# A change to a kernel

A Trainium2 kernel in Tile. Each change is traced through the code before it is run; then its result is given, and at the end why.

## The inputs

From the reference program:

~~~python
kernel_name = 'mk_hybrid_d1_jaxref_r8_52dbc0'
~~~

The reference program's inputs, by name, type and shape:

~~~text
L0_attn_a_x: float32 [4, 1024, 128]
L0_attn_a_Wq: float32 [128, 128]
L0_attn_a_Wk: float32 [128, 128]
L0_attn_a_Wv: float32 [128, 128]
L0_attn_a_Wo: float32 [128, 128]
L0_attn_b_ln_g: float32 [128]
L0_attn_b_ln_b: float32 [128]
L0_attn_b_W_in: float32 [128, 512]
L0_attn_b_conv_w: float32 [256, 4]
L0_attn_b_conv_b: float32 [256]
L0_attn_b_W_xp: float32 [256, 40]
L0_attn_b_W_dt: float32 [8, 256]
L0_attn_b_b_dt: float32 [256]
L0_attn_b_A_log: float32 [256, 16]
L0_attn_b_D_param: float32 [256]
L0_attn_b_W_out: float32 [256, 128]
L0_attn_b_res_scale: float32 [1]
L0_ffn_k0: bool [256, 512]
L0_ffn_k1: bool [512, 512]
L0_ffn_k2: bool [512, 128]
L0_ffn_s0: float32 []
L0_ffn_s1: float32 []
L0_ffn_s2: float32 []
~~~

## The kernel

This version passes the check below.

~~~python
from contextlib import ExitStack, contextmanager
from itertools import chain
import concourse.bass as bass
import concourse.tile as tile
from concourse import bass_utils, mybir
from concourse._compat import with_exitstack
F32 = mybir.dt.float32
BF16 = mybir.dt.bfloat16
I32 = mybir.dt.int32
U8 = mybir.dt.uint8
F32R = mybir.dt.float32r
AF = mybir.ActivationFunctionType
ALU = mybir.AluOpType
AX = mybir.AxisListType
PSUM = bass.MemoryType.PSUM
P = 128
B, T, C = 4, 1024, 128
NP = B // 2
R = 64
NT = T // R
H, HD = 16, 8
W = 32
SCALE = HD**-0.5
NEG = -1.0e30
EPS = 1e-5
FF = 512
E, N, DC, DR = 256, 16, 4, 8
NH = E // P
CH = 512
@with_exitstack
def hybrid_kernel(ctx: ExitStack, tc: tile.TileContext, x, Wq, Wk, Wv, Wo, ln_g, ln_b, W_in, conv_w,
                  conv_b, W_xp, W_dt, b_dt, A_log, D_param, W_out, res_scale, k0, k1, k2, s0, s1, s2, out):
    nc = tc.nc
    keep = []
    class InOrder:
        def __init__(self, engine):
            self.engine = engine
        def __getattr__(self, name):
            def issue(*args, **kwargs):
                ins = getattr(self.engine, name)(*args, **kwargs)
                return tc.keep_in_program_order(ins) if keep else ins
            return issue
    ve, te, sc, gp = (InOrder(e) for e in (nc.vector, nc.tensor, nc.scalar, nc.gpsimd))
    const = ctx.enter_context(tc.tile_pool(name="const", bufs=1))
    xpool = ctx.enter_context(tc.tile_pool(name="xpool", bufs=1))
    small = ctx.enter_context(tc.tile_pool(name="small", bufs=4))
    dram = ctx.enter_context(tc.tile_pool(name="dram", bufs=1, space=bass.MemoryType.DRAM))
    pools = []
    def bank(name):
        return pools[-1].tile([P, CH], F32, tag="ps", name=name)
    @contextmanager
    def banks(n):
        with tc.tile_pool(name=f"psum{len(pools)}", bufs=n, space=PSUM) as pool:
            pools.append(pool)
            yield
            pools.pop()
    xs = []
    for bp in range(NP):
        t = xpool.tile([P, NT, C], F32, tag=f"x{bp}", name=f"x{bp}")
        xs.append(t)
    def load_x(bp, cs, second):
        for c in cs:
            for b2 in range(2):
                (second if b2 else nc.sync).dma_start(
                    xs[bp][b2 * R : (b2 + 1) * R, 4 * c : 4 * c + 4, :],
                    x[2 * bp + b2].rearrange("(m r) c -> r m c", r=R)[:, 4 * c : 4 * c + 4, :],
                )
    ident = const.tile([P, P], F32, name="ident")
    prev_mask = const.tile([P, W], I32, name="prev_mask")
    own_t = const.tile([P, W], F32, name="own_t")
    prev_t = const.tile([P, W], F32, name="prev_t")
    k0s = const.tile([P, 2, FF], U8, name="k0s")
    k1s = const.tile([P, 4, FF], U8, name="k1s")
    k2s = const.tile([P, 4, C], U8, name="k2s")
    scal = const.tile([P, 4], F32, name="scal")
    def load_mlp():
        for t, k in ((k0s, k0), (k1s, k1), (k2s, k2)):
            nc.sync.dma_start(t, k.rearrange("(i p) f -> p i f", p=P))
        for i, s in enumerate((s0, s1, s2, res_scale)):
            nc.sync.dma_start(scal[:, i : i + 1], s.partition_broadcast(P))
    def tables():
        with tc.tile_pool(name="setup", bufs=1) as setup:
            row = setup.tile([P, P], I32, name="row")
            gp.iota(row, pattern=[[0, P]], base=0, channel_multiplier=1)
            col = setup.tile([P, P], I32, name="col")
            gp.iota(col, pattern=[[1, P]], base=0, channel_multiplier=0)
            ve.tensor_tensor(ident, row, col, ALU.is_equal)
            row31 = row
            ve.tensor_single_scalar(row31, row, 31, op=ALU.bitwise_and)
            ve.tensor_tensor(prev_mask, col[:, :W], row31[:, :W], ALU.is_gt)
            ve.tensor_tensor(own_t, col[:, :W], row31[:, :W], ALU.is_ge)
            ve.tensor_tensor(prev_t, row31[:, :W], col[:, :W], ALU.is_gt)
            ve.tensor_copy(spread_ids[:, 0], row31[:, :N])
            ve.tensor_copy(spread_ids[:, 1], col[:, N : 2 * N])
    spread_ids = const.tile([P, 2, N], I32, name="spread_ids")
    neg = const.tile([P, 1], F32, name="neg")
    nc.gpsimd.memset(neg, NEG)
    warm = const.tile([P, 1], F32, name="warm")
    minus_half = const.tile([P, 8], F32, name="minus_half")
    nc.gpsimd.memset(minus_half, -0.5)
    one_t = const.tile([P, 1], F32, name="one_t")
    nc.gpsimd.memset(one_t, 1.0)
    def ln_sums(src, name):
        n = src.shape[1]
        st = small.tile([P, n, 6], F32, tag="st", name=f"st_{name}")
        mv = small.tile([P, n, 2], F32, tag="mv", name=f"mv_{name}")
        for i in range(n):
            if i % 2 == 0:
                yield Piece(ve=0.9)
            ve.bn_stats(st[:, i, :], src[:, i, :])
            ve.bn_aggr(mv[:, i, :], st[:, i, :])
        return mv
    def ln_stats(src, name):
        n = src.shape[1]
        mv = yield from ln_sums(src, name)
        yield Piece(gp=1.7)
        rs = small.tile([P, 2, n], F32, tag="rs", name=f"rs_{name}")
        gp.tensor_scalar_add(rs[:, 0], mv[:, :, 1], EPS)
        gp.tensor_tensor(rs[:, 0], rs[:, 0], minus_half[:, :n], ALU.pow)
        gp.tensor_scalar_mul(rs[:, 1], mv[:, :, 0], -1.0)
        gp.tensor_mul(rs[:, 1], rs[:, 1], rs[:, 0])
        yield Piece()
        return rs
    def ln_apply(dst, src, scale, bias):
        for i in range(src.shape[1]):
            sc.activation(
                dst[:, i, :], src[:, i, :], AF.Identity, bias=bias[:, i : i + 1], scale=scale[:, i : i + 1]
            )
    def attention(actx):
        wp = actx.enter_context(tc.tile_pool(name="attw", bufs=1))
        ap2 = actx.enter_context(tc.tile_pool(name="att2", bufs=2))
        ap3 = actx.enter_context(tc.tile_pool(name="att3", bufs=3))
        pw = actx.enter_context(tc.tile_pool(name="attps", bufs=1, space=PSUM))
        pr = actx.enter_context(tc.tile_pool(name="attpr", bufs=5, space=PSUM))
        tiles = [(bp, m) for bp in range(NP) for m in range(NT)]
        HB = H // 2
        def spare(name):
            return pr.tile([P, CH], F32, tag="pr", name=name)
        kxs = [wp.tile([P, 4, HB, P], F32, name=f"kx{i}") for i in range(2)]
        VQ = W + 4
        vbs = [wp.tile([P, 16, 4, VQ], F32, name=f"vb{i}") for i in range(2)]
        wqkv = wp.tile([P, 3, C], F32, name="wqkv")
        woT = wp.tile([P, C], F32, name="woT")
        wsrc = ap3.tile([P, 4, C], F32, name="wsrc", tag="prod")
        load_x(0, (0,), nc.scalar)
        for i, w in enumerate((Wq, Wk, Wv, Wo)):
            (nc.sync if i % 2 else nc.scalar).dma_start(wsrc[:, i], w)
        sc.activation(warm, neg, AF.Exp)
        load_x(0, range(1, NT // 4), nc.sync)
        load_x(1, range(NT // 4), nc.sync)
        tables()
        def weights_in():
            wt = spare("wt")
            for i in range(4):
                te.transpose(wt[:, i * C : (i + 1) * C], wsrc[:, i], ident)
            sc.copy(wqkv.rearrange("p i c -> p (i c)"), wt[:, : 3 * C])
            sc.copy(woT, wt[:, 3 * C :])
        norms, sums = {}, {}
        def stats(cc, tiles_of=range(4)):
            bp, c = divmod(cc, NT // 4)
            if cc not in sums:
                sums[cc] = small.tile([P, 4, 2], F32, tag="mva", name=f"mva{cc}", bufs=2)
            mv = sums[cc]
            for i in tiles_of:
                st = small.tile([P, 6], F32, tag="sta", name=f"sta{cc}_{i}", bufs=2)
                ve.bn_stats(st, xs[bp][:, 4 * c + i, :])
                ve.bn_aggr(mv[:, i, :], st)
        def scales(cc):
            mv = sums.pop(cc)
            rs = norms[cc] = small.tile([P, 2, 4], F32, tag="rsa", name=f"rsa{cc}", bufs=2)
            gp.tensor_scalar_add(rs[:, 0], mv[:, :, 1], EPS)
            gp.tensor_tensor(rs[:, 0], rs[:, 0], minus_half[:, :4], ALU.pow)
            gp.tensor_scalar_mul(rs[:, 1], mv[:, :, 0], -1.0)
            gp.tensor_mul(rs[:, 1], rs[:, 1], rs[:, 0])
        gp.memset(kxs[0], 0.0)
        for cc in range(2):
            stats(cc)
            scales(cc)
        gp.memset(kxs[1], 0.0)
        for t in vbs:
            gp.memset(t, 0.0)
            for a in range(4):
                gp.memset(t[a * W : (a + 1) * W, :, :, W + a : W + a + 1], 1.0)
        kv = [ap2.tile([P, NT, 2 * C], F32, name=f"kv{bp}", tag="kv") for bp in range(NP)]
        vS = [ap2.tile([P, C, NT], F32, name=f"vS{bp}", tag="vS") for bp in range(NP)]
        prep = {}
        def prep_steps(cc):
            bp, c = divmod(cc, NT // 4)
            yield
            xn = ap2.tile([P, 4, C], F32, name=f"xn{cc}", tag="xn")
            rs = norms.pop(cc)
            for i in range(4):
                sc.activation(
                    xn[:, i, :], xs[bp][:, 4 * c + i, :], AF.Identity, bias=rs[:, 1, i : i + 1],
                    scale=rs[:, 0, i : i + 1],
                )
            yield
            tp = spare(f"tp{cc}")
            for i in range(4):
                te.transpose(tp[:, i * P : (i + 1) * P], xn[:, i, :], ident)
            yield
            xnT = ap2.tile([P, CH], F32, name=f"xnT{cc}", tag="xnT")
            sc.copy(xnT, tp)
            yield
            pq, pk = spare(f"pq{cc}"), spare(f"pk{cc}")
            te.matmul(pk, wqkv[:, 1, :], xnT, start=True, stop=True)
            te.matmul(pq, wqkv[:, 0, :], xnT, start=True, stop=True)
            def project(i):
                pn = spare(f"pn{cc}_{i}")
                te.matmul(
                    pn[:, : 3 * C], xnT[:, i * P : (i + 1) * P], wqkv.rearrange("p i c -> p (i c)"),
                    start=True, stop=True,
                )
                return pn
            qs = ap2.tile([P, 4, C], F32, name=f"qs{cc}", tag="qs")
            def keep_rows(i, pn):
                m = 4 * c + i
                sc.copy(qs[:, i], pn[:, :C])
                sc.copy(kv[bp][:, m], pn[:, C : 3 * C])
                sc.copy(vS[bp][:, :, m], pn[:, 2 * C : 3 * C])
            yield
            kT = ap2.tile([P, CH], F32, name=f"kT{cc}", tag="kT")
            sc.copy(kT, pk)
            kx = kxs[cc % 2]
            queues = ((nc.sync, nc.scalar, nc.gpsimd), (nc.sync, nc.gpsimd))[cc] if cc < 2 else (nc.sync,)
            for h in range(H):
                rows = slice(h * HD, (h + 1) * HD)
                queues[h % len(queues)].dma_start(
                    kx[rows, :, h % HB, :], kT[rows, :].rearrange("p (t x) -> p t x", t=4)
                )
            qT = ap2.tile([P, CH], F32, name=f"qT{cc}", tag="qT")
            sc.copy(qT, pq)
            for i0 in (0, 2):
                yield
                pn = project(i0), project(i0 + 1)
                yield
                keep_rows(i0, pn[0])
                keep_rows(i0 + 1, pn[1])
            vd = dram.tile([4, P, C], F32, name=f"vd{cc}")
            nc.sync.dma_start(vd.rearrange("t p c -> p t c"), kv[bp][:, 4 * c : 4 * c + 4, C:])
            vr = ap2.tile([P, 16, C], F32, name=f"vr{cc}", tag="vr")
            for a in range(4):
                nc.sync.dma_start(
                    vr[a * W : (a + 1) * W], vd.rearrange("t (g k) c -> k (t g) c", k=W)
                )
            prep[cc] = qT, kx, qs, vr
        S, E, prods, prodv, ew, psum, outs = ({} for _ in range(7))
        def scores(i):
            bp, m = tiles[i]
            qT, kx, _, _ = prep[i // 4]
            q0 = i % 4 * P
            before_tile = prep[(i - 1) // 4][1][:, (i - 1) % 4] if m else None
            ps = psum["s", i] = pw.tile([P, H, 2, W], F32, name=f"ps{i}", tag="ps")
            for g in range(4):
                rows = slice(g * W, (g + 1) * W)
                for hf in range(2):
                    ch = slice(hf * 64, hf * 64 + 64)
                    heads = slice(hf * HB, (hf + 1) * HB)
                    q = qT[ch, q0 + g * W : q0 + (g + 1) * W]
                    te.matmul(
                        ps[rows, heads, 0, :], q, kx[ch, i % 4, :, g * W : (g + 1) * W], start=True, stop=True
                    )
                    if g % 2:
                        before = kx[ch, i % 4, :, (g - 1) * W : g * W]
                    elif m:
                        before = before_tile[ch, :, (g + 1) * W : (g + 2) * W]
                    else:
                        continue
                    te.matmul(ps[rows, heads, 1, :], q, before, start=True, stop=True)
            S[i] = ap2.tile([P, H, W + NT - 1], F32, name=f"S{i}", tag="S")
        def keep_scores(i):
            sc.copy(S[i][:, :, :W], psum["s", i][:, :, 0, :])
        def product(i):
            bp, m = tiles[i]
            if m:
                prods[i] = ap3.tile([P, NT - 1, C], F32, name=f"prod{i}", tag="prod")
                gp.tensor_tensor(
                    prods[i][:, :m], kv[bp][:, :m, :C],
                    prep[i // 4][2][:, i % 4 : i % 4 + 1, :].to_broadcast([P, m, C]), ALU.mult,
                )
        def scores_before(i):
            bp, m = tiles[i]
            ps, s = psum.pop(("s", i)), S[i]
            if m:
                ve.copy_predicated(
                    s[:, :, :W], prev_mask.unsqueeze(1).to_broadcast([P, H, W]), ps[:, :, 1, :]
                )
            else:
                for g in range(4):
                    rows = slice(g * W, (g + 1) * W)
                    data = ps[rows, :, 1, :] if g % 2 else neg[rows].unsqueeze(2).to_broadcast([W, H, W])
                    ve.copy_predicated(
                        s[rows, :, :W], prev_mask[rows].unsqueeze(1).to_broadcast([W, H, W]), data
                    )
        def softmax_scores(i):
            bp, m = tiles[i]
            n = W + m
            s = S[i]
            if m:
                ve.tensor_reduce(
                    s[:, :, W:n].rearrange("p h m -> p m h"),
                    prods.pop(i)[:, :m].rearrange("p m (h d) -> p m h d", h=H), AX.X, ALU.add,
                )
            mx = pw.tile([P, H], F32, name=f"mx{i}", tag="mx")
            ve.tensor_reduce(mx, s[:, :, :n], AX.X, ALU.max)
            ve.tensor_tensor(s[:, :, :n], s[:, :, :n], mx.unsqueeze(2).to_broadcast([P, H, n]), ALU.subtract)
        def softmax_exp(i):
            m = tiles[i][1]
            e = ap3.tile([P, H * (W + NT - 1)], F32, name=f"E{i}", tag="E")
            E[i] = e[:, : H * W], e[:, H * W : H * (W + m)].rearrange("p (h m) -> p h m", h=H)
            s = S.pop(i)
            sc.activation(
                E[i][0].rearrange("p (h k) -> p h k", h=H), s[:, :, :W], AF.Exp, scale=SCALE
            )
            if m:
                sc.activation(E[i][1], s[:, :, W : W + m], AF.Exp, scale=SCALE)
        def strided_products(i):
            bp, m = tiles[i]
            if m:
                prodv[i] = ap3.tile([P, C, NT - 1], F32, name=f"prodv{i}", tag="prod")
                gp.tensor_tensor(
                    prodv[i][:, :, :m].rearrange("p (h d) m -> p h d m", h=H),
                    vS[bp][:, :, :m].rearrange("p (h d) m -> p h d m", h=H),
                    E[i][1].unsqueeze(2).to_broadcast([P, H, HD, m]), ALU.mult,
                )
        def strided(i):
            bp, m = tiles[i]
            sums_of = outs[i] = ap2.tile([P, 4, VQ], F32, name=f"or{i}", tag="or")
            if not m:
                gp.memset(sums_of, 0.0)
            else:
                ve.tensor_reduce(
                    sums_of[:, :, :W], prodv.pop(i)[:, :, :m].rearrange("p (j c) m -> p j c m", j=4), AX.X, ALU.add
                )
                ve.tensor_reduce(
                    sums_of[:, :, W:], E[i][1].rearrange("p (j a) m -> p j a m", j=4), AX.X, ALU.add
                )
        def weights(i):
            e = E[i][0]
            pt = psum["t", i] = spare(f"pt{i}")
            for j in range(4):
                te.transpose(pt[:, j * P : (j + 1) * P], e[:, j * P : (j + 1) * P], ident)
        def weights_own(i):
            eo = ap2.tile([P, 16, W], F32, name=f"eo{i}", tag="eo")
            pt3 = psum["t", i].rearrange("p (a q) -> p a q", q=W)
            ve.tensor_tensor(eo, pt3, own_t.unsqueeze(1).to_broadcast([P, 16, W]), ALU.mult)
            ep = ap2.tile([P, 16, W], F32, name=f"ep{i}", tag="ep")
            ew[i] = eo, ep
        def weights_all(i):
            sc.copy(ew[i][1].rearrange("p a q -> p (a q)"), psum.pop(("t", i)))
        def weights_before(i):
            eo, ep = ew[i]
            gp.tensor_sub(ep, ep, eo)
        def spread_values(cc, heads):
            vr = prep[cc][3]
            for a in heads:
                rows = slice(a * W, (a + 1) * W)
                src = vr[rows].rearrange("k g (j a d) -> k (g j) a d", j=4, d=HD)
                dst = vbs[cc % 2][rows].rearrange("k g j c -> k (g j) c")[:, :, :W]
                dst = dst.rearrange("k j (a d) -> k j a d", d=HD)
                sc.copy(dst[:, :, a], src[:, :, a])
        def values(i):
            bp, m = tiles[i]
            eo, ep = (t.rearrange("p (j g) q -> p j g q", g=4) for t in ew.pop(i))
            def value(g, j):
                k, g = divmod(4 * i + g, 16)
                return vbs[k % 2][:, g, j]
            pa = spare(f"pa{i}")[:, : 4 * VQ]
            psum["a", i] = pa.rearrange("p (j c) -> p j c", j=4)
            te.matmul(
                pa, ident, outs.pop(i).rearrange("p j c -> p (j c)"), start=True, stop=False, skip_group_check=True
            )
            for j in range(4):
                for g in range(4):
                    te.matmul(
                        pa[g * W : (g + 1) * W, j * VQ : (j + 1) * VQ], eo[:, j, g], value(g, j),
                        start=False, stop=False, skip_group_check=True,
                    )
            for j in range(4):
                for g in range(4):
                    if g % 2 or m:
                        te.matmul(
                            pa[g * W : (g + 1) * W, j * VQ : (j + 1) * VQ], ep[:, j, g], value(g - 1 if g % 2 else g - 3, j),
                            start=False, stop=j == 3, skip_group_check=True,
                        )
        def divide(i):
            pa = psum.pop(("a", i))
            rden = small.tile([P, 4, 4], F32, name=f"rden{i}", tag="rden", bufs=2)
            ve.reciprocal(rden, pa[:, :, W:])
            o = outs[i] = ap2.tile([P, C], F32, name=f"o{i}", tag="o")
            ve.tensor_tensor(
                o.rearrange("p (j a d) -> p j a d", j=4, a=4),
                pa[:, :, :W].rearrange("p j (a d) -> p j a d", a=4),
                rden.unsqueeze(3).to_broadcast([P, 4, 4, HD]), ALU.mult,
            )
        def turn_out(i):
            psum["o", i] = spare(f"po{i}")
            te.transpose(psum["o", i][:, :P], outs.pop(i), ident)
        def keep_out(i):
            outs[i] = ap2.tile([P, P], F32, name=f"oT{i}", tag="oT")
            sc.copy(outs[i], psum.pop(("o", i))[:, :P])
        def project_out(i):
            psum["y", i] = spare(f"py{i}")
            te.matmul(psum["y", i][:, :C], outs.pop(i), woT, start=True, stop=True)
        def residual(i):
            bp, m = tiles[i]
            ve.tensor_add(xs[bp][:, m, :], xs[bp][:, m, :], psum.pop(("y", i))[:, :C])
        LEAD = 7
        starts = {(cc if cc < 2 else 4 * cc) - LEAD: cc for cc in range(len(tiles) // 4)}
        preps = []
        last = len(tiles)
        for i in range(-LEAD, last + 5):
            def at(k, stage):
                if 0 <= i + k < last:
                    stage(i + k)
            if i == -LEAD:
                weights_in()
            if i == 0:
                load_mlp()
            at(-1, strided_products)
            at(1, product)
            at(-2, weights)
            at(0, scores_before)
            at(-4, divide)
            at(-2, strided)
            at(-2, weights_own)
            at(-2, weights_all)
            at(-2, weights_before)
            at(-5, project_out)
            at(-5, residual)
            at(1, scores)
            at(1, keep_scores)
            at(0, softmax_scores)
            at(0, softmax_exp)
            if i in starts:
                preps.append(prep_steps(starts[i]))
            for p in preps:
                next(p, None)
            at(-4, turn_out)
            at(-3, values)
            at(-4, keep_out)
            for p in preps:
                next(p, None)
            cc, step = divmod(i + LEAD, 4)
            if cc + 2 < last // 4:
                stats(cc + 2, range(step, step + 1))
                if step == 3:
                    scales(cc + 2)
            cc, step = divmod(i + 1, 4)
            if 0 <= cc < last // 4:
                spread_values(cc, range(step, step + 1))
    with ExitStack() as actx:
        keep.append(True)
        attention(actx)
        keep.clear()
    class Piece:
        def __init__(self, banks=0, evict=False, same=False, ready=None, urgent=False, **us):
            self.banks, self.us, self.evict, self.same, self.ready = banks, us, evict, same, ready
            self.urgent = urgent
        def hurries(self):
            return self.urgent() if callable(self.urgent) else self.urgent
    def fill(us, banks=1, ready=None, **more):
        return Piece(banks, pe=us, ready=ready, **more)
    def more(us):
        return Piece(pe=us, same=True)
    def urgent(**us):
        return Piece(urgent=True, **us)
    def evict(**us):
        return Piece(evict=True, **us)
    class Work:
        def __init__(self, pieces):
            self.pieces = pieces
            self.held = 0
            self.next = next(pieces, None)
        def run(self):
            self.held = self.next.banks + (0 if self.next.evict else self.held)
            self.next = next(self.pieces, None)
        def may(self):
            return self.next is not None and (self.next.ready is None or self.next.ready())
    def weave(*works):
        while any(w.next for w in works):
            for w in works:
                if w.may():
                    w.run()
    fw = ctx.enter_context(tc.tile_pool(name="ffnw", bufs=1))
    fx = ctx.enter_context(tc.tile_pool(name="ffnx", bufs=2))
    with tc.tile_pool(name="kload", bufs=1) as kl:
        sign = fw.tile([P, 2], F32, name="sign")
        below = fw.tile([P, 2], F32, name="below")
        ve.tensor_single_scalar(sign, scal[:, 0:2], 0.0, op=ALU.is_gt)
        ve.tensor_single_scalar(below, scal[:, 0:2], 0.0, op=ALU.is_lt)
        ve.tensor_sub(sign, sign, below)
        total = fw.tile([P, 1], F32, name="total")
        ve.tensor_mul(below, scal[:, 0:2], sign)
        ve.tensor_scalar_mul(below, below, 2.0)
        ve.tensor_mul(total, below[:, 0:1], below[:, 1:2])
        ve.tensor_mul(total, total, scal[:, 2:3])
        twice = fw.tile([P, 2], F32, name="twice")
        ve.tensor_scalar_mul(twice, sign, 2.0)
        w0 = fw.tile([P, FF], F32R, name="w0")
        diff = kl.tile([P, FF], F32, name="diff")
        ve.tensor_sub(diff, k0s[:, 0], k0s[:, 1])
        ve.tensor_scalar_mul(w0, diff, twice[:, 0:1])
        w1 = fw.tile([P, 4, FF], F32R, name="w1")
        ve.tensor_scalar(w1, k1s, twice[:, 1:2], sign[:, 1:2], ALU.mult, ALU.subtract)
        w2 = fw.tile([P, 4, C], F32R, name="w2")
        ve.tensor_scalar(w2, k2s, 2.0, -1.0, ALU.mult, ALU.add)
    fed = set()
    CT = NT // 4
    HALF = CT // 2
    h1_free = [True]
    def mlp(u, tiles, split, pool, lane, own=None):
        nt = tiles.shape[1]
        cols = nt * C
        parts = 2 if split else 1
        kind = F32R if split else F32
        def wt(w):
            return w if split else w.bitcast(F32)
        def empty(dst, src, relu):
            if relu:
                sc.activation(dst[:, 0], src, AF.Relu)
            else:
                sc.copy(dst[:, 0], src)
            if split:
                high = dst[:, 0].bitcast(F32)
                if relu:
                    ve.scalar_tensor_tensor(dst[:, 1], src, 0.0, high, ALU.max, ALU.subtract)
                else:
                    ve.tensor_sub(dst[:, 1], src, high)
        stats = yield from ln_stats(tiles, f"f{u}")
        yield Piece(sc=1.7)
        xn = fx.tile([P, nt, C], F32, name=f"fxn{u}", tag=f"fxn{lane}", bufs=1)
        ln_apply(xn, tiles, stats[:, 0], stats[:, 1])
        yield fill(1.2)
        tp = bank(f"ftp{u}")[:, :cols]
        for i in range(nt):
            te.transpose(tp[:, i * P : (i + 1) * P], xn[:, i, :], ident)
        yield evict(sc=0.6, ve=0.7 if split else 0)
        xnT = pool.tile([P, 2, cols], kind, name=f"fxnT{u}", tag=f"fxnT{lane}")
        empty(xnT, tp, False)
        for f0 in (0, 2):
            yield fill(1.0 if split else 1.8, 2, ready=(lambda: own or h1_free[0]) if f0 == 0 else None)
            if f0 == 0:
                if own:
                    h1 = own(u)
                else:
                    h1 = pool.tile([P, 4, 2, cols], kind, name=f"h1{u}", tag="h1")
                    h1 = [h1[:, f] for f in range(4)]
                    h1_free[0] = False
                h2 = pool.tile([P, 4, cols], F32, name=f"h2{u}", tag=f"h2{lane}")
            pf = [bank(f"pf{u}_{f0 + f}")[:, :cols] for f in range(2)]
            for f in range(2):
                w = wt(w0[:, (f0 + f) * P : (f0 + f + 1) * P])
                for s in range(parts):
                    te.matmul(pf[f], w, xnT[:, s], start=s == 0, stop=s == parts - 1)
            yield evict(sc=1.2, ve=1.4 if split else 0)
            for f in range(2):
                empty(h1[f0 + f], pf[f], True)
        for f0 in (0, 2):
            yield fill(2.0 if split else 1.8, 2)
            pg = [bank(f"pg{u}_{f0 + f}")[:, :cols] for f in range(2)]
            for f in range(2):
                for i in range(4):
                    if (i == 0 and f) or (i == 2 and not split):
                        yield more(2.0 if split else 1.8)
                    w = wt(w1[:, i, (f0 + f) * P : (f0 + f + 1) * P])
                    for s in range(parts):
                        te.matmul(pg[f], w, h1[i][:, s], start=i + s == 0, stop=i == 3 and s == parts - 1)
            yield evict(sc=1.2)
            for f in range(2):
                sc.activation(h2[:, f0 + f], pg[f], AF.Relu)
        if not own:
            h1_free[0] = True
        for i in range(nt):
            if i == 0:
                yield fill(2.0)
                po = bank(f"pfo{u}")[:, :cols]
            elif i == 2:
                yield more(2.0)
            for f in range(4):
                te.matmul(
                    po[:, i * C : (i + 1) * C], h2[:, f, i * P : (i + 1) * P], w2[:, f].bitcast(F32),
                    start=f == 0, stop=f == 3,
                )
        yield evict(ve=0.75)
        xc = tiles.rearrange("p m c -> p (m c)")
        ve.scalar_tensor_tensor(xc, po, total, xc, ALU.mult, ALU.add)
    def early(bp, c, *args):
        yield from mlp(f"a{bp}_{c}", xs[bp][:, 4 * c : 4 * c + 4, :], True, *args)
        fed.add(("a", bp, c))
    def late(bp, c, *args):
        f = c // HALF
        yield Piece(ready=lambda: all(("o", b, f) in fed for b in (2 * bp, 2 * bp + 1)), same=True)
        tiles = xs[bp][:, 4 * c : 4 * c + 4, :]
        yield from mlp(f"b{bp}_{c}", tiles, True, *args)
        for b2 in range(2):
            nc.sync.dma_start(
                out[2 * bp + b2].rearrange("(m r) c -> r m c", r=R)[:, 4 * c : 4 * c + 4, :],
                tiles[b2 * R : (b2 + 1) * R],
            )
    def late_batch(b, groups, *args):
        yield Piece(ready=lambda: ("o", b, 1) in fed, same=True)
        g = slice(groups[0], groups[-1] + 1)
        tiles = own_x[b][:, g]
        yield from mlp(f"c{b}_{groups[0]}", tiles, True, *args)
        nc.sync.dma_start(out[b, T // 2 :].rearrange("(g p) c -> p g c", p=P)[:, g], tiles)
    mw = ctx.enter_context(tc.tile_pool(name="mamw", bufs=1))
    mn = ctx.enter_context(tc.tile_pool(name="mamn", bufs=2))
    f1 = ctx.enter_context(tc.tile_pool(name="ffn1", bufs=1))
    def vec(name, src, n):
        t = mw.tile([P, n], F32, name=name)
        nc.gpsimd.dma_start(t, src.rearrange("(h p) -> p h", p=P))
        return t
    g_t, b_t = vec("ln_g", ln_g, 1), vec("ln_b", ln_b, 1)
    cb_t, bdt_t, dp_t = vec("cb", conv_b, NH), vec("bdt", b_dt, NH), vec("dp", D_param, NH)
    w_in = mw.tile([P, 2 * E], F32, name="w_in")
    nc.sync.dma_start(w_in, W_in)
    w_xp = mw.tile([P, NH, 6 * N + DR], F32, name="w_xp")
    xp = W_xp.rearrange("(h p) r -> p h r", p=P)
    for i in range(3):
        nc.gpsimd.dma_start(w_xp[:, :, 2 * N * i : 2 * N * (i + 1)], xp[:, :, DR:])
    nc.gpsimd.dma_start(w_xp[:, :, 6 * N :], xp[:, :, :DR])
    w_dt = mw.tile([6 * N + DR, E], F32, name="w_dt")
    nc.gpsimd.dma_start(w_dt[6 * N :, :], W_dt)
    a_t = mw.tile([P, NH, N], F32, name="a_t")
    nc.gpsimd.dma_start(a_t, A_log.rearrange("(h p) n -> p h n", p=P))
    sc.activation(a_t, a_t, AF.Exp)
    ve.tensor_scalar_mul(a_t, a_t, -1.0)
    w_out = mw.tile([P, NH, C], F32, name="w_out")
    nc.sync.dma_start(w_out, W_out.rearrange("(h p) c -> p h c", p=P))
    gp.tensor_scalar_mul(w_out, w_out, scal[:, 3:4])
    w_conv = mw.tile([P, DC, E], F32, name="w_conv")
    with tc.tile_pool(name="cload", bufs=1) as cl:
        taps = cl.tile([P, E, DC], F32, name="taps")
        nc.sync.dma_start(taps, conv_w.partition_broadcast(P))
        ve.tensor_mul(
            w_conv, w_in[:, :E].unsqueeze(1).to_broadcast([P, DC, E]), taps.rearrange("p e k -> p k e")
        )
    skip_d = mw.tile([P, NH, P], F32, name="skip_d")
    for h in range(NH):
        gp.tensor_scalar_mul(skip_d[:, h], ident, dp_t[:, h : h + 1])
    carry = [mw.tile([P, NH, N], F32, name=f"carry{b2}") for b2 in range(2)]
    spread = mw.tile([P, N, P], BF16, name="spread")
    parts_in_order = [(b, f) for bp in range(NP) for f in range(2) for b in (2 * bp, 2 * bp + 1)]
    order_of = {k: i for i, k in enumerate(parts_in_order)}
    PAIRS = N // 2
    units = [(b, f, h, j) for b, f in parts_in_order for h in range(NH) for j in range(PAIRS)]
    PER = NH * PAIRS
    mamba_in, mamba_pre, prepared = {}, {}, set()
    now = [0]
    def mamba_norm(bp, c):
        u = f"{bp}_{c}"
        f = c // HALF
        tiles = xs[bp][:, 4 * c : 4 * c + 4, :]
        before = order_of[2 * bp, f] - 4
        yield Piece(
            same=True, ready=lambda: ("a", bp, c) in fed and (before < 0 or (*parts_in_order[before + 1], 0) in prepared)
        )
        mv = yield from ln_sums(tiles, f"z{u}")
        yield Piece(gp=2.2)
        rs = small.tile([P, 5, 4], F32, tag="rs2", name=f"rs_z{u}", bufs=2)
        gp.tensor_scalar_add(rs[:, 0], mv[:, :, 1], EPS)
        gp.tensor_scalar(rs[:, 1], mv[:, :, 1], 1.0 + EPS, EPS * EPS, ALU.mult, ALU.add)
        both = rs[:, 0:2].rearrange("p a n -> p (a n)")
        gp.tensor_tensor(both, both, minus_half, ALU.pow)
        gp.tensor_scalar_mul(rs[:, 4], mv[:, :, 0], -1.0)
        gp.tensor_mul(rs[:, 2:4], rs[:, 0:2], rs[:, 4:5].to_broadcast([P, 2, 4]))
        gp.tensor_scalar_add(rs[:, 0], rs[:, 0], 1.0)
        yield Piece()
        yield Piece(sc=1.7)
        xn = fx.tile([P, 4, C], F32, name=f"mxn{u}", tag="mxn", bufs=1)
        ln_apply(xn, tiles, rs[:, 1], rs[:, 3])
        if c % HALF == 0:
            to = mamba_in[bp, f] = mn.tile([P, 2, DC - 1 + CH], F32, name=f"mxnT{bp}_{f}", tag="mxnT")
            if f:
                gp.tensor_copy(to[:, :, : DC - 1], mamba_in[bp, 0][:, :, CH:])
            else:
                gp.memset(to[:, :, : DC - 1], 0.0)
        yield fill(1.2)
        tp = bank(f"mtp{u}")
        for i in range(4):
            te.transpose(tp[:, i * P : (i + 1) * P], xn[:, i, :], ident)
        yield Piece(sc=1.7, same=True)
        ln_apply(tiles, tiles, rs[:, 0], rs[:, 2])
        yield evict(sc=0.6)
        t0 = DC - 1 + c % HALF * 4 * R
        sc.activation(
            mamba_in[bp, f][:, :, t0 : t0 + 4 * R].rearrange("p b (m r) -> p m b r", r=R),
            tp.rearrange("p (m b r) -> p m b r", b=2, r=R), AF.Identity, bias=b_t, scale=g_t,
        )
        fed.add(("n", bp, c))
    def gate_of(v, gate, xnT):
        yield fill(1.8, 2)
        pz = [bank(f"pz{v}_{h}") for h in range(NH)]
        for h in range(NH):
            te.matmul(pz[h], w_in[:, E + h * P : E + (h + 1) * P], xnT[:, DC - 1 :], start=True, stop=True)
        yield evict(sc=3.8)
        for h in range(NH):
            sc.activation(gate[:, h], pz[h], AF.Silu)
    def mamba_pre_half(b, f):
        bp, b2, place = b // 2, b % 2, order_of[b, f]
        yield Piece(
            ready=lambda: all(("n", bp, c) in fed for c in range(f * HALF, (f + 1) * HALF))
            and (place < 4 or ("o", *parts_in_order[place - 4]) in fed),
            same=True,
        )
        v = f"{b}_{f}"
        xnT = mamba_in[bp, f][:, b2, :]
        gate = m2.tile([P, NH, CH], F32, name=f"gate{v}", tag="gate", bufs=4)
        if place:
            yield from gate_of(v, gate, xnT)
        yield Piece(same=True, ready=lambda: place < 3 or now[0] >= (place - 2) * PER + 3)
        def late():
            return now[0] >= (place - 1) * PER + 3
        u2 = m2.tile([P, NH, CH], F32, name=f"u2{v}", tag="u2", bufs=3)
        for h in range(NH):
            for k in range(DC):
                if h + k == 0:
                    yield fill(1.8, 2, urgent=late)
                    pc = [bank(f"pc{v}_{h}") for h in range(NH)]
                elif k % 2 == 0:
                    yield Piece(pe=1.8, urgent=late)
                te.matmul(
                    pc[h], w_conv[:, k, h * P : (h + 1) * P], xnT[:, k : k + CH], start=k == 0, stop=k == DC - 1
                )
        yield evict(sc=3.9)
        for h in range(NH):
            sc.activation(u2[:, h], pc[h], AF.Silu, bias=cb_t[:, h : h + 1])
        yield Piece(same=True, ready=lambda: place < 2 or late())
        dt = m2.tile([P, NH, CH], F32, name=f"dt{v}", tag="dt")
        du = m2.tile([P, NH, CH], F32, name=f"du{v}", tag="du")
        bc = m2.tile([6 * N, CH], BF16, name=f"bc{v}", tag="bc")
        bd = dram.tile([N, CH], F32, name=f"bd{v}")
        dtl = m1.tile([6 * N + DR, CH], F32, name=f"dtl{v}", tag="dtl")
        mamba_pre[b, f] = gate, u2, dt, du, bc, bd
        yield urgent()
        yield fill(1.8, urgent=True)
        px = bank(f"px{v}")
        for h in range(NH):
            te.matmul(px[: 6 * N + DR], w_xp[:, h], u2[:, h], start=h == 0, stop=h == NH - 1)
        yield evict(sc=1.2, ve=1.4)
        ve.tensor_copy(bc, px[: 6 * N])
        res = dtl
        ve.tensor_sub(res[: 4 * N], px[: 4 * N], bc[: 4 * N])
        sc.copy(dtl[6 * N :], px[6 * N : 6 * N + DR])
        w = m1.tile([P, NH, CH], F32, name=f"w{v}", tag="w")
        sc.copy(w[:N, 0], px[:N])
        nc.sync.dma_start(bd, w[:N, 0])
        yield fill(1.8, 2, urgent=True)
        pd = [bank(f"pd{v}_{h}") for h in range(NH)]
        for h in range(NH):
            te.matmul(pd[h], w_dt[6 * N :, h * P : (h + 1) * P], dtl[6 * N :], start=True, stop=True)
        sc.copy(bc[: 4 * N], res[: 4 * N])
        e = m1.tile([P, NH, CH], F32, name=f"e{v}", tag="e")
        for h in range(NH):
            yield Piece(-1, urgent=True, sc=1.3) if h else Piece(1, evict=True, sc=1.3)
            sc.activation(e[:, h], pd[h], AF.Abs, bias=bdt_t[:, h : h + 1])
            sc.activation(dt[:, h], pd[h], AF.Relu, bias=bdt_t[:, h : h + 1])
        yield urgent(sc=1.1, ve=0.7)
        ve.tensor_sub(res[: 2 * N], res[: 2 * N], bc[: 2 * N])
        sc.activation(e, e, AF.Exp, scale=-1.0)
        yield urgent(sc=1.7)
        sc.activation(w, e, AF.Identity, bias=one_t)
        sc.copy(bc[: 2 * N], res[: 2 * N])
        yield urgent(ve=1.6)
        for h in range(NH):
            ve.scalar_tensor_tensor(e[:, h], w[:, h], 1.0, e[:, h], ALU.subtract, ALU.subtract)
        yield urgent(sc=3.7, gp=1.3)
        gp.tensor_sub(dt[:, 0], dt[:, 0], e[:, 0])
        sc.activation(w, w, AF.Ln)
        yield urgent(gp=1.3)
        gp.tensor_sub(dt[:, 1], dt[:, 1], e[:, 1])
        for h in range(NH):
            yield urgent(gp=1.3)
            gp.tensor_add(dt[:, h], dt[:, h], w[:, h])
            yield urgent(gp=1.3)
            gp.tensor_mul(du[:, h], dt[:, h], u2[:, h])
            prepared.add((b, f, h))
        if not place:
            yield from gate_of(v, gate, xnT)
    def mamba_out(bp, f):
        pair = [(2 * bp + b2, f) for b2 in range(2)]
        yield Piece(ready=lambda: all(("g", *k) in fed for k in pair), same=True)
        for q in range(HALF):
            yield fill(2.2)
            po = bank(f"pmo{bp}_{f}{q}")
            for b2 in range(2):
                if b2:
                    yield more(2.2)
                gate = mamba_pre[pair[b2]][0]
                for i in range(4):
                    t0 = (4 * q + i) * R
                    for h in range(NH):
                        te.matmul(
                            po[b2 * R : (b2 + 1) * R, i * C : (i + 1) * C], gate[:, h, t0 : t0 + R], w_out[:, h],
                            start=h == 0, stop=h == NH - 1,
                        )
            yield evict(ve=0.75)
            c = f * HALF + q
            xc = xs[bp][:, 4 * c : 4 * c + 4, :].rearrange("p m c -> p (m c)")
            ve.tensor_add(xc, xc, po)
        fed.update(("o", *k) for k in pair)
    own_x = {}
    def mamba_out_own(b):
        yield Piece(ready=lambda: ("g", b, 1) in fed, same=True)
        gate = mamba_pre[b, 1][0]
        rows = slice((b % 2) * R, (b % 2 + 1) * R)
        own_x[b] = fx.tile([P, 4, C], F32, name=f"ox{b}", tag="mxn", bufs=1)
        yield fill(1.7)
        po = bank(f"pmo{b}_own")
        for g in range(4):
            if g == 2:
                yield more(1.7)
            cols = slice(g * C, (g + 1) * C)
            for h in range(NH):
                te.matmul(
                    po[:, cols], gate[:, h, g * P : (g + 1) * P], w_out[:, h], start=h == 0, stop=False,
                    skip_group_check=True,
                )
            for k in range(2):
                te.matmul(
                    po[k * R : (k + 1) * R, cols], ident[rows, rows], xs[b // 2][rows, NT // 2 + 2 * g + k, :],
                    start=False, stop=True, skip_group_check=True,
                )
        yield evict(sc=0.6)
        sc.copy(own_x[b].rearrange("p g c -> p (g c)"), po)
        fed.add(("o", b, 1))
    def scans(wide, ready):
        bss, dbs, das, hss = {}, {}, {}, {}
        py = {}
        last = len(units) - 1
        def load_b(i):
            if i <= last:
                b, f, h, j = units[i]
                ready(b, f, h)
                bss[i] = m2.tile([P, 2, CH], F32, name=f"bs{i}", tag="bs", bufs=3)
                nc.sync.dma_start(bss[i], mamba_pre[b, f][5][2 * j : 2 * j + 2, :].partition_broadcast(P))
        def drive(i):
            if i <= last:
                b, f, h, _ = units[i]
                dbs[i] = m2.tile([P, 2, CH], F32, name=f"db{i}", tag="db", bufs=3)
                gp.tensor_tensor(
                    dbs[i], mamba_pre[b, f][3][:, h].unsqueeze(1).to_broadcast([P, 2, CH]), bss.pop(i), ALU.mult
                )
        def decay(i, k):
            if i <= last:
                b, f, h, j = units[i]
                n = 2 * j + k
                das[i, k] = wide.tile([P, CH], F32, name=f"da{i}_{k}", tag="da", bufs=2)
                sc.activation(das[i, k], mamba_pre[b, f][2][:, h], AF.Exp, scale=a_t[:, h, n : n + 1])
        def fold(i):
            if 0 <= i <= last:
                gp.tensor_add(hss[i][:, 0], hss[i][:, 0], hss[i][:, 1])
        def total(i):
            if not 0 <= i <= last:
                return
            b, f, h, j = units[i]
            if j == 0:
                py[b, f, h] = wide.tile([P, CH], F32, name=f"pys{b}_{f}{h}", tag="pys")
                te.matmul(py[b, f, h], skip_d[:, h], mamba_pre[b, f][1][:, h], start=True, stop=False)
            te.matmul(py[b, f, h], ident, hss.pop(i)[:, 0], start=False, stop=j == PAIRS - 1)
        def gated(i):
            if not 0 <= i <= last:
                return
            b, f, h, j = units[i]
            if j == PAIRS - 1:
                gate = mamba_pre[b, f][0]
                ve.tensor_mul(gate[:, h], gate[:, h], py.pop((b, f, h)))
                if h == NH - 1:
                    fed.add(("g", b, f))
        for i in range(3):
            load_b(i)
        for i in range(2):
            drive(i)
        for k in range(2):
            decay(0, k)
        for i, (b, f, h, j) in enumerate(units):
            now[0] = i
            load_b(i + 3)
            fold(i - 1)
            drive(i + 2)
            pc = wide.tile([P, 2, CH], F32, name=f"pcc{i}", tag="pcc")
            for k in range(2):
                te.matmul(
                    pc[:, k], spread[: 6 * N, 2 * j + k, :], mamba_pre[b, f][4], start=True, stop=True
                )
            hs = m2.tile([P, 2, CH], F32, name=f"hs{i}", tag="hs")
            db = dbs.pop(i)
            for k in range(2):
                n = 2 * j + k
                first = carry[b % 2][:, h, n : n + 1] if f else 0.0
                ve.tensor_tensor_scan(hs[:, k], das.pop((i, k)), db[:, k], first, ALU.mult, ALU.add)
            decay(i + 1, 0)
            evictions()
            pieces()
            if f == 0:
                sc.copy(carry[b % 2][:, h, 2 * j : 2 * j + 2].unsqueeze(2), hs[:, :, CH - 1 :])
            decay(i + 1, 1)
            gated(i - 3)
            hss[i] = m2.tile([P, 2, CH], F32, name=f"hc{i}", tag="hc", bufs=4)
            ve.tensor_tensor(hss[i], hs, pc, ALU.mult)
            total(i - 2)
            evictions()
            pieces()
        fold(last)
        for i in (last - 1, last):
            gated(i - 1)
            total(i)
        gated(last)
    SPARE = 3
    RATES = {"pe": 2.9, "ve": 1.2, "sc": 2.4, "gp": 1.2}
    works = []
    owed = dict.fromkeys(RATES, 0.0)
    def issue(w):
        for k, us in w.next.us.items():
            owed[k] -= us
        w.run()
    def evictions():
        for w in works:
            while w.next is not None and w.next.evict:
                issue(w)
    def pieces(forced=False):
        for k, rate in RATES.items():
            owed[k] = min(max(owed[k], -2 * rate) + (0 if forced else rate / 2), rate / 2)
        left = SPARE - sum(w.held for w in works)
        for w in works:
            moved = False
            while w.may() and not w.next.evict and w.next.banks <= left:
                if moved and not w.next.same:
                    break
                if not (forced or w.next.hurries()) and any(us and owed[k] <= 0 for k, us in w.next.us.items()):
                    break
                left -= w.next.banks
                issue(w)
                moved = True
            if forced and moved:
                break
    def ready(*part):
        while part not in prepared:
            evictions()
            pieces(forced=True)
    def stream(*kinds):
        for k in kinds:
            yield from k
    work = ExitStack()
    m1 = work.enter_context(tc.tile_pool(name="mam1", bufs=1))
    m2 = work.enter_context(tc.tile_pool(name="mam2", bufs=2))
    def in_scan_buffers(u):
        return [m2.tile([P, 2, CH], F32R, name=f"h1{u}_{f}", tag="hc", bufs=4) for f in range(4)]
    first_half = range(HALF)
    second_half = range(HALF, CT)
    lanes = [
        Work(stream(
            early(0, lane, f1, lane, *[in_scan_buffers] * lane),
            early(0, 2 + lane, f1, lane),
            early(1, lane, f1, lane),
            early(1, 2 + lane, f1, lane),
            *(late(0, 2 * q + lane, f1, lane) for q in range(CT // 2)),
            late(1, lane, f1, lane),
            *(late_batch(B - 2, range(4), f1, lane) for _ in range(lane, 1)),
        ))
        for lane in range(2)
    ]
    with banks(8):
        first = [
            Work(stream(*(mamba_norm(0, c) for c in first_half))),
            Work(mamba_pre_half(*parts_in_order[0])),
        ]
        turn = 0
        while (*parts_in_order[0], 0) not in prepared:
            turn += 1
            if turn == 12:
                ve.tensor_tensor(
                    spread,
                    spread_ids[:, 0].unsqueeze(2).to_broadcast([P, N, P]),
                    spread_ids[:, 1].unsqueeze(2).to_broadcast([P, N, P]),
                    ALU.is_equal,
                )
            wanted = first[-1].may() and "pe" in first[-1].next.us
            for w in first + ([] if wanted else lanes):
                if w.may():
                    w.run()
        for w in lanes:
            while w.next.evict or w.held:
                w.run()
    with banks(SPARE), tc.tile_pool(name="wide", bufs=1, space=PSUM) as wide:
        keep.append(True)
        works.extend([
            first[-1],
            Work(stream(*(mamba_pre_half(*k) for k in parts_in_order[1:]))),
            Work(stream(*(mamba_norm(0, c) for c in second_half), *(mamba_norm(1, c) for c in range(CT)))),
            Work(stream(mamba_out(0, 0), mamba_out(0, 1), mamba_out(1, 0), mamba_out_own(B - 2))),
            *lanes,
        ])
        scans(wide, ready)
        while any(w.next for w in works):
            evictions()
            pieces(forced=True)
        keep.clear()
    with banks(8):
        weave(Work(mamba_out_own(B - 1)))
        work.close()
        with tc.tile_pool(name="ffn_last", bufs=1) as pool:
            def own(u):
                return [pool.tile([P, 2, 2 * C], F32R, name=f"h1{u}_{f}", tag=f"h1{u}_{f}") for f in range(4)]
            weave(*(Work(late_batch(B - 1, range(2 * k, 2 * k + 2), pool, k, own)) for k in range(2)))
_INS = ["L0_attn_a_x", "L0_attn_a_Wq", "L0_attn_a_Wk", "L0_attn_a_Wv", "L0_attn_a_Wo",
        "L0_attn_b_ln_g", "L0_attn_b_ln_b", "L0_attn_b_W_in", "L0_attn_b_conv_w", "L0_attn_b_conv_b",
        "L0_attn_b_W_xp", "L0_attn_b_W_dt", "L0_attn_b_b_dt", "L0_attn_b_A_log", "L0_attn_b_D_param",
        "L0_attn_b_W_out", "L0_attn_b_res_scale", "L0_ffn_k0", "L0_ffn_k1", "L0_ffn_k2",
        "L0_ffn_s0", "L0_ffn_s1", "L0_ffn_s2"]
def kernel(**inputs):
    import numpy as np
    import concourse.bacc as bacc
    nc = bacc.Bacc("TRN2", target_bir_lowering=False, num_devices=1)
    arrays, args = {}, []
    for name in _INS:
        a = np.ascontiguousarray(inputs[name])
        if a.ndim == 0:
            a = a.reshape(1)
        arrays[f"in_{name}_dram"] = a
        args.append(nc.dram_tensor(f"in_{name}_dram", a.shape, mybir.dt.from_np(a.dtype), kind="ExternalInput").ap())
    args.append(nc.dram_tensor("out_0_dram", (B, T, C), F32, kind="ExternalOutput").ap())
    with tile.TileContext(nc) as tc:
        hybrid_kernel(tc, *args)
    r = bass_utils.run_bass_kernel_spmd(nc, [arrays], core_ids=[0])
    return r.results[0]["out_0_dram"]
~~~

## The check

Each version is built for the chip and then run in the instruction-level simulator with its race detector on. The run must end, and the outputs must be finite and agree with the reference within bounds. A version can fail by a data race, a semaphore race, a deadlock, NaN or inf, wrong values, a read of memory that it has not written, or a refusal by the build. The simulator fills memory that was never written with NaN and refuses most reads of bytes that still belong to an earlier tile. Tile gives a tile its slot at its first write; tiles of one tag take their slots in the order in which the code first writes them, while other ready work may be reordered; a deadlock over slots is found when the kernel is built.

## Change 1, to the kernel above

~~~diff
--- before.py
+++ after.py
@@ -100,10 +100,26 @@
     nc.gpsimd.memset(minus_half, -0.5)
     one_t = const.tile([P, 1], F32, name="one_t")
     nc.gpsimd.memset(one_t, 1.0)
+    among_scans = [False]
     def ln_sums(src, name):
         n = src.shape[1]
         st = small.tile([P, n, 6], F32, tag="st", name=f"st_{name}")
         mv = small.tile([P, n, 2], F32, tag="mv", name=f"mv_{name}")
+        if among_scans[0]:
+            for i in range(n):
+                if i % 2 == 0:
+                    yield Piece(sc=0.9)
+                sc.activation(waste, src[:, i, :], AF.Identity, accum_out=mv[:, i, 0:1])
+            yield Piece(gp=0.2)
+            gp.tensor_scalar_mul(st[:, :, 0], mv[:, :, 0], -1.0 / C)
+            yield Piece()
+            for i in range(n):
+                if i % 2 == 0:
+                    yield Piece(sc=0.9)
+                sc.activation(waste, src[:, i, :], AF.Square, bias=st[:, i, 0:1], accum_out=mv[:, i, 1:2])
+            yield Piece(gp=0.2)
+            gp.tensor_scalar_mul(mv, mv, 1.0 / C)
+            return mv
         for i in range(n):
             if i % 2 == 0:
                 yield Piece(ve=0.9)
@@ -505,6 +521,7 @@
         ve.tensor_scalar(w1, k1s, twice[:, 1:2], sign[:, 1:2], ALU.mult, ALU.subtract)
         w2 = fw.tile([P, 4, C], F32R, name="w2")
         ve.tensor_scalar(w2, k2s, 2.0, -1.0, ALU.mult, ALU.add)
+    waste = fw.tile([P, C], F32, name="waste")
     fed = set()
     CT = NT // 4
     HALF = CT // 2
@@ -992,7 +1009,9 @@
             Work(stream(mamba_out(0, 0), mamba_out(0, 1), mamba_out(1, 0), mamba_out_own(B - 2))),
             *lanes,
         ])
+        among_scans[0] = True
         scans(wide, ready)
+        among_scans[0] = False
         while any(w.next for w in works):
             evictions()
             pieces(forced=True)
~~~

### Trace

1. The diff in order.
   - Hunk 1a adds `among_scans = [False]`, a Python flag.
   - Hunk 1b adds a branch to `ln_sums`. Two passes of `sc.activation` write `waste`, with `accum_out` into `mv[:, i, 0:1]` and then `mv[:, i, 1:2]`. Two `gp.tensor_scalar_mul` write `st[:, :, 0]` and `mv`. Pool `small`, tags `st` and `mv`, 4 buffers each.
   - Hunk 2 adds `waste`, [128, 128] F32, in pool `fw` (bufs=1).
   - Hunk 3 sets the flag before `scans(wide, ready)` and clears it after.
   - No PSUM bank, semaphore or DRAM tensor is touched.

2. The names. Is `waste` bound when `ln_sums` runs? It is assigned at function level after the `kload` block. The branch runs only with the flag True, set long after. Attention uses its own `stats`, not `ln_sums`. The closure resolves. The flag is read once, at a generator's first resumption past its `tile` calls, so a generator caught halfway by either assignment completes its own branch whole.

3. The arithmetic, with n = 4 and C = 128.
   - Pass one leaves mv[:, i, 0] = Σx for i = 0..3.
   - `gp.tensor_scalar_mul(st[:, :, 0], mv[:, :, 0], -1.0 / C)` leaves -mean in four strided columns.
   - Pass two computes Square(x + st[:, i, 0:1]) with accumulation, so mv[:, i, 1] = Σ(x-mean)².
   - `gp.tensor_scalar_mul(mv, mv, 1.0 / C)` gives mean in column 0 and population variance in column 1.

   Consumers read `mv[:, :, 1]` plus `EPS` and `mv[:, :, 0]` times -1, the layout `bn_aggr` delivered. Column 0 stays an unscaled sum until the last multiply, and st is taken from it once before that multiply, so nothing is divided twice. Two-pass fp32 variance is no less accurate than needed. The values agree.

4. Bytes read before written.
   - Does the accumulator add onto the fresh `mv` memory? The Trainium skill says ACTIVATE adds its fp32 results along the free dimension into the engine's accumulator and can give that as an output. The sum forms in the engine, and `mv` receives the result.
   - Columns 1..5 of each `st` row stay unwritten. Only `st[:, i, 0:1]` is read, and all four i are written by the one strided multiply.
   - The final multiply reads all 8 elements of `mv`, both columns written for every i.
   - `waste` is written and never read.

   Nothing unwritten is read.

5. Operand legality. The bias is a [128, 1] fp32 SBUF column, the per-partition pointer form already used by `ln_apply`. The Identity pass has immediate scale and bias. GpSimd operands are all SBUF. Outputs are F32, so a low-precision accumulation check has nothing to refuse. Square and Identity are activation functions, and the build places any table load needed before an activation. Each operand is accepted on its engine.

6. Ordering.
   - `waste` is overwritten by each ScalarE activation and by no other engine; that engine's queue is strict FIFO, and Tile tracks the repeated writes.
   - ScalarE `mv` column 0 → GpSimd read → GpSimd `st` → ScalarE bias → ScalarE `mv` column 1 → GpSimd multiply is a chain of tracked RAW and WAW edges on tiles from `pool.tile`.
   - `src` is a slice of `xs` or `own_x`. Its last writer, such as the `scalar_tensor_tensor` of `early` or the `tensor_add` of `mamba_out`, is traced before the generator reads it (in the norm stream and the `late` work because of the ready test on `fed`), so the new reads are ordered after it.
   - Later writers of `xs`, such as `ln_apply(tiles, tiles, ...)`, get a WAR edge.

   No unordered pair appears.

7. Slots of `st` and `mv` under fixed program order. Can a tile wait for one whose last use comes later in the same in-order queue? Generators that can hold a pair are the norm stream and two lanes: three at once, each holding one pair. Four buffers cover three. A lane must complete a whole `mlp` before taking another pair. `st` is now first written by GpSimd, later than before, but live pairs still number at most three. The suspicion closes on the count.

8. Piece accounting. The new pieces carry `sc=0.9` or `gp=0.2`, or nothing in the bare `Piece()`, with zero banks and no `evict`; `owed` has keys `sc` and `gp`. Each yield precedes its work. First trip, i = 0: a piece, then two activations; i = 2: a piece, then two more. After the last `gp` multiply the generator returns, and the callers yield their own next piece. Slower pacing is overridden by `pieces(forced=True)` in `ready` and in the closing loop, which ignore `owed`. Guards on `mxnT`, `u2`, `dt`, `h1` are flags (`prepared`, `now[0]`, `h1_free`), so they hold at any pace. `mxn` for `own_x` follows `("g", 2, 1)`, which already requires every norm. No new cycle forms.

9. Space in bytes per partition, 32-byte padding, while the scans run.
   - const 4768
   - xpool 16384
   - small 384+128+128+64+64+64+192+128 = 1152
   - fw 128+2048+8192+2048 = 12416
   - fx 6144
   - mw 160+2048+832+1024+128+1024+4096+1024+256+4096 = 14688
   - mn 8256
   - f1 8192+16384+16384 = 40960
   - m1 10240
   - m2 16384+12288+8192+8192+2048+12288+12288+8192+16384 = 96256

   The sum is 211264. Adding 512 for `waste` gives 211776 against about 208 KiB, so about 1,000 remain. `kload` and `cload` are gone by then. It fits, narrowly.

10. Late users. `late_batch` generators that start after the flag clears take the VectorE path unchanged; one starting earlier sees n = 4 and the shapes above. The last stage with n = 2 runs with the flag False.

11. Weighing. The riskiest new access is the bias read of `st[:, i, 0:1]` by ScalarE right after GpSimd wrote it; the tracked edge from `gp.tensor_scalar_mul(st[:, :, 0], ...)` closes it. The residual risks are the margin of about 1,000 bytes and the accumulator's exact handling by the builder. A pass is expected.

Verdict before the run: it passes the check (chance of passing: 84 in 100).

### Result

The version passed the check.

## Why change 1 passed

A near version deadlocked:

~~~text
DeadlockException: Deadlock detected!
Tile waste_fa1_3_4888 (needed by I-4913, InstActivation from kernel.py::40) is waiting for a slot of tag 'waste' of pool 'ffnx' (bufs=1); all of that tag's slots are held by waste_fa1_2_4638.
Tile bs21_5031 (needed by I-5032, InstDMACopy from kernel.py::854) is waiting for a slot of tag 'bs' of pool 'mam2' (bufs=3); all of that tag's slots are held by bs18_4943, bs19_4978, bs20_5005.
If the tiles on a line above must be live at the same time, raise bufs= for their tag or give some of them another tag.
  line 1043, in kernel: with tile.TileContext(nc) as tc:
~~~

From that version to this one:

~~~diff
--- before.py
+++ after.py
@@ -107,5 +107,4 @@
         mv = small.tile([P, n, 2], F32, tag="mv", name=f"mv_{name}")
         if among_scans[0]:
-            waste = fx.tile([P, C], F32, tag="waste", name=f"waste_{name}", bufs=1)
             for i in range(n):
                 if i % 2 == 0:
@@ -523,4 +522,5 @@
         w2 = fw.tile([P, 4, C], F32R, name="w2")
         ve.tensor_scalar(w2, k2s, 2.0, -1.0, ALU.mult, ALU.add)
+    waste = fw.tile([P, C], F32, name="waste")
     fed = set()
     CT = NT // 4
~~~

The place most likely to break is the scratch output of the new activations. Three generators can be inside `ln_sums` during the scans: the norm stream and two lanes. `pieces()` interleaves them at each yield, while `keep` fixes their program order.

Here `waste = fw.tile([P, C], F32, name="waste")` is called once, so every generator overwrites the same tile. It never asks for a second slot or waits for a release. The overwrites are all on ScalarE, in program order, and nothing reads them.

The near version called `fx.tile(..., tag="waste", ..., bufs=1)` in each generator. Its message names `waste_fa1_3_4888` waiting for the slot held by `waste_fa1_2_4638`, the tiles of `early(1, 3)` and `early(1, 2)`. `waste_fa1_2_4638` is held until its generator's last Square. Likely that Square, or work it needs, was traced after the other lane's first activation I-4913, so the in-order ScalarE stream could not reach it. The `bs21_5031` line is likely the same stall seen through the scan's loads; the message does not give that chain.

The deciding rule comes from the code and message: under fixed program order, interleaved generators cannot each need a tile of a one-slot tag until a later piece if the holder's last use, or work it needs, is traced behind the next one's first write on the same in-order engine; a guard such as `h1_free` keeps the next one's first write behind the holder's last use.

The trace in hindsight. The forecast was right. Step 6 came nearest to the deciding point: `waste` is written only by ScalarE in queue order. Step 7 asked the right slot question, with three holders against four buffers, but only for `st` and `mv`; it did not say that the single `waste` allocation keeps a one-buffer tile out of the same trap. Step 9 recounts to 211264 bytes, 211776 with `waste`, leaving about 1,000 under about 208 KiB. The pass settles the two residual doubts of step 11 for the build and simulator: space and the accumulator output. It settles nothing about the chip.

To carry over. When a generator interleaved with others under fixed program order gains a scratch tile, check whether it is allocated per generator and held across a yield, and compare its buffers with the generators that can hold one at once. A single shared tile whose contents nobody reads avoids that slot wait.
